# A change to a kernel

A Trainium2 kernel in Tile for eight cores. Each change is traced through the code before it is run; then its result is given, and at the end why.

## The inputs

From the reference program:

~~~python
kernel_name = 'mk_conv_seq_d2_conv_nchw128_r2_b4e403'
~~~

The reference program's inputs, by name, type and shape, before any split over the cores:

~~~text
x: bfloat16 [16, 64, 64, 64]
L0_conv_w1: bfloat16 [64, 64, 3, 3]
L0_conv_b1: bfloat16 [64]
L0_conv_w2: bfloat16 [64, 64, 3, 3]
L0_conv_b2: bfloat16 [64]
L1_conv_qkv_w: bfloat16 [192, 64]
L1_conv_o1_w: bfloat16 [64, 64]
L1_conv_o2_w: bfloat16 [64, 64]
L1_conv_kln_w: bfloat16 [8, 1, 8]
L1_conv_kln_b: bfloat16 [8, 1, 8]
L1_conv_vln_w: bfloat16 [8, 1, 8]
L1_conv_vln_b: bfloat16 [8, 1, 8]
~~~

## The kernel

This version passes the check below.

~~~python
import numpy as np
from concourse import mybir, bass
from concourse.masks import make_identity
from concourse.libnrt import PhysicalAddress, get_dma_mask_from_physical, logical_to_physical_core_id
ACTF = mybir.ActivationFunctionType
ALU = mybir.AluOpType
AX = mybir.AxisListType
BF = mybir.dt.bfloat16
F32 = mybir.dt.float32
ENG = mybir.EngineType
def input_shard_spec():
    return {"x": (("core_a", "core_b", "hbm"), None, None, None)}
def kernel(tc, ins, outs):
    nc = tc.nc
    out = outs[0]
    x = ins["x"]
    N = 4096
    idx = np.arange(128)
    eye = np.eye(128, dtype=np.float32)
    same = (idx[:, None] // 8 == idx[None, :] // 8).astype(np.float32)
    hm = (idx[:, None] % 64 // 8 == np.arange(8)[None, :]).astype(np.float32)
    gones = (idx[:, None] // 8 == np.arange(16)[None, :]).astype(np.float32)
    half = (idx[:, None] // 64 == idx[None, :] // 64).astype(np.float32)
    mats = nc.inline_tensor(np.concatenate([eye - same / 8.0, gones, half], axis=1).astype(np.float32))
    msk = nc.inline_tensor(np.concatenate([same[:, :64] / N, same[:, :64], hm], axis=1).astype(np.float32))
    with (
        tc.sbuf_pool(name="sb", bufs=1) as sb,
        tc.sbuf_pool(name="wk", bufs=2) as wk,
        tc.psum_pool(name="pp", bufs=1) as pp,
    ):
        zz = sb.tile([128, 512], BF, name="zz")
        nc.vector.memset(zz[:], 0.0)
        xs = [sb.tile([128, 34, 64], BF, name=f"xs{i}") for i in range(2)]
        nc.gpsimd.dma_start(out=xs[0][64:128, 0:18, :], in_=x[0][:, 31:49, :])
        ident = sb.tile([128, 128], BF, name="ident")
        make_identity(nc, ident[:])
        ident = ident[:]
        wn = sb.tile([128, 576], BF, name="wn")
        nc.sync.dma_start(out=wn[0:64, :], in_=ins["L0_conv_w1"].rearrange("o i a b -> o (i a b)"))
        nc.scalar.dma_start(out=wn[64:128, :], in_=ins["L0_conv_w2"].rearrange("o i a b -> o (i a b)"))
        nc.sync.dma_start(out=xs[0][0:64, 1:18, :], in_=x[0][:, 0:17, :])
        nc.sync.dma_start(out=xs[0][0:64, 18:34, :], in_=x[0][:, 17:33, :])
        nc.scalar.dma_start(out=xs[0][64:128, 18:33, :], in_=x[0][:, 49:64, :])
        nc.sync.dma_start(out=xs[1][0:64, 1:34, :], in_=x[1][:, 0:33, :])
        nc.sync.dma_start(out=xs[1][64:128, 0:33, :], in_=x[1][:, 31:64, :])
        warm = sb.tile([128, 1], F32, name="warm")
        nc.scalar.activation(warm[:], zz[:, 0:1], ACTF.Sqrt)
        bias_h = sb.tile([128, 2], BF, name="bias_h")
        for h in range(2):
            for j in range(2):
                nc.gpsimd.dma_start(out=bias_h[64 * h:64 * h + 64, j:j + 1], in_=ins[f"L0_conv_b{j + 1}"].rearrange("(a b) -> a b", b=1))
        mat = sb.tile([128, 272], BF, name="mat")
        nc.gpsimd.dma_start(out=mat[:], in_=mats[:])
        mk = sb.tile([128, 136], F32, name="mk")
        nc.gpsimd.dma_start(out=mk[:], in_=msk[:])
        qkvw = ins["L1_conv_qkv_w"].rearrange("(h t d) i -> t h d i", t=3, d=8)
        wvk = sb.tile([128, 2, 64], BF, name="wvk")
        lm = sb.tile([128, 2, 64], BF, name="lm")
        on2 = sb.tile([64, 2, 64], BF, name="on2")
        nc.gpsimd.dma_start(out=wvk[0:64, 0, :], in_=qkvw[2])
        nc.gpsimd.dma_start(out=wvk[64:128, 0, :], in_=qkvw[1])
        nc.gpsimd.dma_start(out=lm[0:64, 0, :], in_=ins["L1_conv_o1_w"][:, :])
        nc.gpsimd.dma_start(out=lm[64:128, 0, :], in_=qkvw[0])
        nc.gpsimd.dma_start(out=on2[:, 0, :], in_=ins["L1_conv_o2_w"][:, :])
        kb = sb.tile([64, 2, 64], BF, name="kb")
        for j, n in enumerate(("L1_conv_kln_w", "L1_conv_kln_b")):
            src = ins[n].rearrange("h a d -> a (h d)").broadcast_to((64, 64))
            nc.gpsimd.dma_start(out=kb[:, j, :], in_=src)
        colh = sb.tile([128, 2], BF, name="colh")
        for j, s in enumerate(("w", "b")):
            nc.gpsimd.dma_start(out=colh[0:64, j:j + 1], in_=ins[f"L1_conv_vln_{s}"].rearrange("h a d -> (h d) a"))
            nc.gpsimd.dma_start(out=colh[64:128, j:j + 1], in_=ins[f"L1_conv_kln_{s}"].rearrange("h a d -> (h d) a"))
        XT = [sb.tile([128, 34, 66], BF, name=f"XT{i}") for i in range(2)]
        T = [sb.tile([128, 66, 34], BF, name=f"T{i}") for i in range(2)]
        XF = [sb.tile([128, 32, 64], BF, name=f"XF{i}") for i in range(2)]
        OA = [sb.tile([128, 32, 64], BF, name=f"OA{i}") for i in range(2)]
        stage = [sb.tile([128, 8, 2048], BF, name=f"stage{i}") for i in range(2)]
        for i in range(2):
            nc.vector.memset(xs[i][0:64, 0:1, :], 0.0)
            nc.vector.memset(xs[i][64:128, 33:34, :], 0.0)
            for j in (0, 65):
                nc.vector.memset(XT[i][:, :, j:j + 1], 0.0)
                nc.vector.memset(T[i][:, j:j + 1, :], 0.0)
            nc.vector.memset(T[i][0:64, :, 0:1], 0.0)
            nc.vector.memset(T[i][64:128, :, 33:34], 0.0)
        MT = [sb.tile([128, 128], BF, name=f"MT{i}") for i in range(2)]
        o2bd = sb.tile([128, 128], BF, name="o2bd")
        nc.gpsimd.memset(o2bd[:], 0.0)
        rh = [sb.tile([128, 64], BF, name=f"rh{i}") for i in range(2)]
        centre_t = mat[:, 0:128]
        gones_t = mat[:, 128:144]
        half_t = mat[:, 144:272]
        W1 = sb.tile([128, 9, 64], BF, name="W1")
        W2 = sb.tile([128, 9, 64], BF, name="W2")
        bias = sb.tile([128, 2], F32, name="bias")
        nc.vector.tensor_copy(bias[:, 0:1], bias_h[:, 0:1])
        nc.vector.tensor_scalar(bias[:, 1:2], bias_h[:, 1:2], 1.0 / 3.0, None, op0=ALU.mult)
        def one(tag, shape, dt=F32):
            return pp.tile([128, *shape], dt, name=f"p{tag}", tag=f"p{tag}")
        def pair(n, shape):
            return [one(f"{n}{h}", shape) for h in "ab"]
        def small(n, shape, dt=F32):
            return one(f"s{n}", shape, dt)
        def spin(t, n):
            for _ in range(n):
                nc.tensor.matmul(t[:], zz[:, 0:128], zz[:], start=True, stop=True)
        def weights():
            pz = one("2a", [512])
            spin(pz, 6)
            for n, a, b in ((0, 0, 5), (1, 5, 9)):
                pw = small(n, [8, 128], BF)
                for t in range(a, b):
                    for c in range(2):
                        nc.tensor.transpose(pw[64 * c:64 * c + 64, t - a, :], wn[:, t:t + 568:9], ident)
                nc.scalar.copy(W1[:, a:b, :], pw[:, 0:b - a, 0:64])
                nc.vector.tensor_scalar(W2[:, a:b, :], pw[:, 0:b - a, 64:128], 1.0 / 3.0, None, op0=ALU.mult)
            spin(pz, 1)
            nc.vector.tensor_copy(XT[1][:, :, 1:65], xs[1][:])
            for t in (wvk, lm, on2):
                nc.gpsimd.tensor_copy(t[:, 1, :], t[:, 0, :])
        nc.vector.tensor_copy(XT[0][:, 0:18, 1:65], xs[0][:, 0:18, :])
        nc.vector.tensor_copy(XT[0][:, 18:34, 1:65], xs[0][:, 18:34, :])
        b1 = bias[:, 0:1]
        b2 = bias[:, 1:2]
        def conv1(i, row, rows, n, mid=None):
            ps = pair(n, [16, 32])
            for t in range(9):
                if mid and t == 5:
                    mid()
                dy, dx = divmod(t, 3)
                for r in range(2):
                    for c in range(2):
                        nc.tensor.matmul(
                            ps[r][64 * c:64 * c + 64, 0:rows, :],
                            W1[64 * r:64 * r + 64, t, :],
                            XT[i][64 * r:64 * r + 64, row + dy:row + dy + rows, 32 * c + dx:32 * c + dx + 32],
                            start=(t == 0), stop=(t == 8),
                        )
            return lambda: conv1_out(i, row, rows, ps)
        def conv1_out(i, row, rows, ps):
            for r in range(2):
                lo = 32 * r + row + 1
                for o, s, cs, ci, co in (
                    (0, 0, 128, slice(0, 32), slice(1, 33)),
                    (0, 64, 64, slice(0, 1), slice(33, 34)),
                    (64, 0, 64, slice(31, 32), slice(0, 1)),
                ):
                    dst = T[i][o:o + cs, lo:lo + rows, co]
                    src = ps[r][s:s + cs, 0:rows, ci]
                    if r == 0:
                        nc.scalar.activation(dst, src, ACTF.Relu, bias=b1[s:s + cs], scale=1.0)
                    else:
                        nc.vector.tensor_scalar(dst, src, b1[s:s + cs], 0.0, op0=ALU.add, op1=ALU.max)
        def conv2_mm(i, n, row, rows, res, mid=None):
            ps = pair(n, [16, 32])
            if res:
                for r in range(2):
                    for c in range(2):
                        nc.tensor.matmul(ps[r][64 * c:64 * c + 64, 0:rows, :], ident[:, 64 * c:64 * c + 64], XT[i][:, row + 1:row + 1 + rows, 32 * r + 1:32 * r + 33], start=True, stop=False)
            for t in range(9):
                dy, dx = divmod(t, 3)
                if mid and t in mid:
                    mid[t]()
                for r in range(2):
                    for c in range(2):
                        lo = 32 * c + row + dy
                        nc.tensor.matmul(
                            ps[r][64 * c:64 * c + 64, 0:rows, :],
                            W2[64 * r:64 * r + 64, t, :],
                            T[i][64 * r:64 * r + 64, lo:lo + rows, dx:dx + 32],
                            start=(t == 0 and not res), stop=(t == 8),
                        )
            return ps
        def conv2(i, row, rows, n):
            conv2_out(i, row, rows, conv2_mm(i, n, row, rows, False))
        def conv2_out(i, row, rows, ps, res=False):
            lo = row + 1
            for r in range(2):
                xv = XT[i][:, lo:lo + rows, 32 * r + 1:32 * r + 33]
                if res:
                    nc.scalar.activation(xv, ps[r][:, 0:rows, :], ACTF.Identity, bias=b2, scale=1.0)
                    continue
                nc.vector.scalar_tensor_tensor(out=xv, in0=ps[r][:, 0:rows, :], scalar=b2, in1=xv, op0=ALU.add, op1=ALU.add)
            if row == 0:
                nc.vector.tensor_copy(XT[i][0:64, 33, 1:65], XT[i][64:128, 1, 1:65])
            if row + rows == 32:
                nc.vector.tensor_copy(XT[i][64:128, 0, 1:65], XT[i][0:64, 32, 1:65])
        def conv_last(i, n, row, rows, res=False):
            conv_last_out(i, row, rows, conv2_mm(i, n, row, rows, res), res)
        def conv_last_out(i, row, rows, ps, res=False):
            for r in range(2):
                dst = XF[i][:, row:row + rows, 32 * r:32 * r + 32]
                src = ps[r][:, 0:rows, :]
                if not res:
                    xv = XT[i][:, row + 1:row + 1 + rows, 32 * r + 1:32 * r + 33]
                    nc.vector.scalar_tensor_tensor(out=xv, in0=src, scalar=b2, in1=xv, op0=ALU.add, op1=ALU.add)
                    nc.vector.tensor_scalar(dst, xv, 0.0, None, op0=ALU.max)
                elif r == 0 or res == 2:
                    nc.scalar.activation(dst, src, ACTF.Relu, bias=b2, scale=1.0)
                else:
                    nc.vector.tensor_scalar(dst, src, b2, 0.0, op0=ALU.add, op1=ALU.max)
        def piece(i, conv, row, rows, n):
            if conv == 5:
                conv_last(i, n, row, rows)
            elif conv % 2 == 0:
                conv1(i, row, rows, n)()
            else:
                conv2(i, row, rows, n)
        def conv_round(i, rnd, n):
            conv, k = divmod(rnd, 2)
            piece(i, conv, 16 * k, 16, n)
        WVK = sb.tile([128, 128], BF, name="WVK")
        O1T = sb.tile([64, 64], BF, name="O1T")
        Q = sb.tile([128, 64], F32, name="Q")
        WW = sb.tile([64, 64], F32, name="WW")
        BK = sb.tile([64, 64], BF, name="BK")
        rhc = sb.tile([128, 64], BF, name="rhc")
        col = sb.tile([128, 3], F32, name="col")
        bvm = sb.tile([64, 64], BF, name="bvm")
        def l1_setup(part):
            if part == 0:
                p = small(0, [128])
                nc.tensor.matmul(p[:], wvk[:].rearrange("p a b -> p (a b)"), centre_t, start=True, stop=True)
                nc.scalar.copy(WVK[:], p[:])
                p = small(1, [64])
                nc.tensor.matmul(p[:], on2[:].rearrange("p a b -> p (a b)"), ident[0:64, 0:64], start=True, stop=True)
                nc.scalar.copy(o2bd[0:64, 0:64], p[0:64, :])
                nc.scalar.copy(o2bd[64:128, 64:128], p[64:128, :])
            elif part == 1:
                p = small(0, [64])
                nc.tensor.matmul(p[0:64, :], lm[0:64, 0, :], ident[0:64, 0:64], start=True, stop=True)
                nc.scalar.copy(O1T[:], p[0:64, :])
                nc.gpsimd.tensor_copy(col[:, 0:2], colh[:])
                nc.gpsimd.tensor_scalar(col[:, 2:3], col[:, 0:1], 1.0 / N, None, op0=ALU.mult)
                for j, dst in ((0, WW), (1, BK)):
                    nc.gpsimd.tensor_tensor(dst[:], kb[:, j, :], mk[0:64, 0:64], op=ALU.mult)
                    nc.gpsimd.tensor_scalar(dst[:], dst[:], col[0:64, 0:1], None, op0=ALU.mult)
                nc.gpsimd.tensor_scalar(bvm[:], mk[0:64, 64:128], col[0:64, 1:2], None, op0=ALU.mult)
                nc.gpsimd.tensor_copy(rhc[0:64, :], ident[0:64, 0:64])
            else:
                p = small(1, [64])
                nc.tensor.matmul(p[64:128, :], bvm[:], O1T[:], start=True, stop=True)
                nc.scalar.copy(Q[64:128, :], p[64:128, :])
                nc.gpsimd.tensor_scalar(rhc[64:128, :], Q[64:128, :], col[64:128, 1:2], None, op0=ALU.mult)
        S, SQ, PK, SD, RR = {}, {}, {}, {}, {}
        def xchunk(i, q):
            return XF[i][:, 8 * q:8 * q + 8, :].rearrange("p a b -> p (a b)")
        def kv_cm(i, q, n, defer=False):
            xf = xchunk(i, q)
            cm = [one(t, [512]) for t in n] if isinstance(n, tuple) else pair(n, [512])
            for h in range(2):
                for c in range(2):
                    nc.tensor.matmul(cm[h][64 * c:64 * c + 64], WVK[64 * h:64 * h + 64, 64 * c:64 * c + 64], xf[64 * h:64 * h + 64, :], start=True, stop=True)
            sq = [wk.tile([128, 512], BF, name="sq", tag="sq", bufs=6) for _ in range(2)]
            nc.scalar.activation(sq[0][:], cm[0][:], ACTF.Square)
            SQ[i, q] = sq
            def second():
                nc.scalar.activation(sq[1][:], cm[1][:], ACTF.Square)
            if defer:
                return second
            second()
        def kv_pk(i, q, n, dve=(0, 0)):
            xf = xchunk(i, q)
            pk = pair(n, [4, 128])
            for s in range(4):
                for h in range(2):
                    for c in range(2):
                        m = 2 * s + c
                        nc.tensor.matmul(pk[h][64 * c:64 * c + 64, s, :], xf[64 * h:64 * h + 64, 64 * m:64 * m + 64], WVK[64 * h:64 * h + 64, :], start=True, stop=True)
            st = S[i, q]
            PK[i, q] = pk
            for h in range(2):
                if dve is None:
                    continue
                if dve[h]:
                    nc.vector.tensor_copy(st[:, 4 * h:4 * h + 4, 0:64], pk[h][:, :, 0:64])
                else:
                    nc.scalar.copy(st[:, 4 * h:4 * h + 4, 0:64], pk[h][:, :, 0:64])
        def kv_tok(i, q, n):
            xf = xchunk(i, q)
            pk = [one(t, [4, 128]) for t in n] if isinstance(n, tuple) else pair(n, [4, 128])
            for s in range(4):
                for h in range(2):
                    for c in range(2):
                        m = 2 * s + c
                        nc.tensor.matmul(pk[h][64 * c:64 * c + 64, s, :], xf[64 * h:64 * h + 64, 64 * m:64 * m + 64], WVK[64 * h:64 * h + 64, :], start=True, stop=True)
            st = wk.tile([128, 8, 144], BF, name="st", tag="st", bufs=4)
            S[i, q] = st
            sqt = wk.tile([128, 128, 8], BF, name="sqt", tag="sqt", bufs=2)
            for h in range(2):
                nc.scalar.activation(sqt[:, 64 * h:64 * h + 64, :].rearrange("p a d -> p (a d)"), pk[h][:].rearrange("p a b -> p (a b)"), ACTF.Square)
            a1 = wk.tile([128, 128, 4], F32, name="a1", tag="a1", bufs=2)
            nc.gpsimd.tensor_tensor(a1[:], sqt[:, :, 0:4], sqt[:, :, 4:8], op=ALU.add)
            a2 = wk.tile([128, 128, 2], F32, name="a2", tag="a2", bufs=2)
            nc.gpsimd.tensor_tensor(a2[:], a1[:, :, 0:2], a1[:, :, 2:4], op=ALU.add)
            ssq = wk.tile([128, 8, 16], F32, name="ssq", tag="ssq", bufs=2)
            nc.gpsimd.tensor_tensor(ssq[:].rearrange("p a (b o) -> p (a b) o", o=1), a2[:, :, 0:1], a2[:, :, 1:2], op=ALU.add)
            PK[i, q] = pk
            SQ[i, q] = ssq
        def tok_copy(i, q, dve=False):
            for h in range(2):
                cp = nc.vector.tensor_copy if dve and h else nc.scalar.copy
                cp(S[i, q][:, 4 * h:4 * h + 4, 0:128], PK[i, q][h][:])
        def tok_norm(i, q, defer=False):
            return kv_norm(i, q, S[i, q], SQ[i, q][:], None, defer)
        def kv_ss(i, q, n, eng=None, defer=False):
            eng = eng or nc.vector
            ssp = small(n, [8, 16])
            for h in range(2):
                for s in range(4):
                    nc.tensor.matmul(ssp[:, 4 * h + s, :], SQ[i, q][h][:, 128 * s:128 * s + 128], gones_t, start=True, stop=True)
            st = wk.tile([128, 8, 144], BF, name="st", tag="st", bufs=4)
            S[i, q] = st
            return kv_norm(i, q, st, ssp[:], eng, defer)
        def v_copy(i, q):
            for h in range(2):
                nc.scalar.copy(S[i, q][:, 4 * h:4 * h + 4, 0:64], PK[i, q][h][:, :, 0:64])
        def kv_norm(i, q, st, ss, eng=None, defer=False):
            eng = eng or nc.vector
            sd = wk.tile([128, 8, 16], F32, name="sd", tag="sd", bufs=3)
            SD[i] = sd
            nc.scalar.activation(sd[:], ss, ACTF.Sqrt, scale=1.0 / 7.0)
            sde = wk.tile([128, 8, 16], F32, name="sde", tag="sde", bufs=3)
            eng.tensor_scalar(sde[:], sd[:], 1e-5, None, op0=ALU.add)
            pr = wk.tile([128, 8, 8], F32, name="pr", tag="pr", bufs=3)
            eng.tensor_tensor(pr[:], sde[:, :, 0:8], sde[:, :, 8:16], op=ALU.mult)
            rr = wk.tile([128, 8, 8], F32, name="rr", tag="rr", bufs=3)
            def recip():
                nc.vector.reciprocal(rr[:], pr[:])
            def cols():
                nc.gpsimd.tensor_scalar(st[:, :, 136:144], sd[:, :, 0:8], 1e-5, None, op0=ALU.add)
                nc.gpsimd.tensor_tensor(st[:, :, 128:136], rr[:], sde[:, :, 8:16], op=ALU.mult)
            RR[i, q] = rr
            if defer:
                return recip, cols
            recip()
            cols()
        def kv_k(i, q, pool=None):
            st, pk, rr = S[i, q], PK.get((i, q)), RR[i, q]
            if pool:
                kk = st[:, :, 64:128].rearrange("p g (h d) -> p g h d", d=8)
                pool.tensor_tensor(kk, kk, rr[:].rearrange("p g (h o) -> p g h o", o=1).broadcast_to((128, 8, 8, 8)), op=ALU.mult)
                return
            for h in range(2):
                g = slice(4 * h, 4 * h + 4)
                nc.vector.tensor_tensor(
                    st[:, g, 64:128].rearrange("p g (h d) -> p g h d", d=8),
                    pk[h][:, :, 64:128].rearrange("p g (h d) -> p g h d", d=8),
                    rr[:, g, :].rearrange("p g (h o) -> p g h o", o=1).broadcast_to((128, 4, 8, 8)),
                    op=ALU.mult,
                )
        R = {}
        def r_chunk(i, q):
            if q == 0:
                R[i] = small(1, [80])
            for g in range(8):
                st = S[i, q]
                nc.tensor.matmul(R[i][:], st[:, g, 0:128], st[:, g, 64:144], start=(q == 0 and g == 0), stop=(q == 3 and g == 7))
        MM = {}
        def mix_a(i, last):
            Rt = R[i]
            t1 = wk.tile([64, 64], BF, name="t1", tag="t1")
            sv = wk.tile([128, 1], F32, name="sv", tag="sv")
            j8 = wk.tile([128, 8], F32, name="j8", tag="j8")
            o1s = wk.tile([64, 64], BF, name="o1s", tag="o1s")
            nc.scalar.activation(warm[:], last, ACTF.Gelu)
            nc.vector.scalar_tensor_tensor(out=j8[0:64], in0=Rt[0:64, 64:72], scalar=1.0, in1=mk[0:64, 128:136], op0=ALU.mult, op1=ALU.mult, accum_out=sv[0:64, 0:1])
            nc.vector.scalar_tensor_tensor(out=j8[64:128], in0=Rt[64:128, 72:80], scalar=col[64:128, 2:3], in1=mk[64:128, 128:136], op0=ALU.mult, op1=ALU.mult, accum_out=sv[64:128, 0:1])
            nc.vector.tensor_tensor(t1[:], Rt[0:64, 0:64], WW[:], op=ALU.mult)
            nc.vector.tensor_scalar(o1s[:], O1T[:], sv[0:64, 0:1], None, op0=ALU.mult)
            MM[i] = t1, o1s, sv
        def mix_g(i):
            t1, o1s, sv = MM[i]
            G = small(0, [64])
            nc.tensor.matmul(G[64:128, :], t1[:], O1T[:], start=True, stop=False)
            nc.tensor.matmul(G[64:128, :], BK[:], o1s[:], start=False, stop=True)
            nc.vector.scalar_tensor_tensor(out=rh[i][64:128, :], in0=Q[64:128, :], scalar=sv[64:128, 0:1], in1=G[64:128, :], op0=ALU.mult, op1=ALU.add)
        def mix_b(i):
            Mp = small(1, [2, 64])
            lmf = lm[:].rearrange("p a b -> p (a b)")
            nc.tensor.matmul(Mp[:], lmf, rhc[:].rearrange("p (o c) -> p o c", o=1).broadcast_to((128, 2, 64)), start=True, stop=False)
            nc.tensor.matmul(Mp[:], lmf[64:128], rh[i][64:128].rearrange("p (o c) -> p o c", o=1).broadcast_to((64, 2, 64)), start=False, stop=True)
            nc.vector.tensor_tensor(MT[i][:], Mp[:].rearrange("p a b -> p (a b)"), half_t, op=ALU.mult)
        G1 = {}
        def u_a(i, lo, n, tag):
            p = one(tag, [512])[:, 0:n]
            x = XF[i][:].rearrange("p a b -> p (a b)")[:, lo:lo + n]
            nc.tensor.matmul(p, MT[i][:], x, start=True, stop=True)
            g1 = wk.tile([128, 512], BF, name="g1", tag="g1", bufs=4)
            nc.scalar.activation(g1[:, 0:n], p, ACTF.Gelu)
            G1[i, lo] = g1
        def u_b(i, lo, n, tag, dve=False):
            p = one(tag, [512])[:, 0:n]
            x = XF[i][:].rearrange("p a b -> p (a b)")[:, lo:lo + n]
            oa = OA[i][:].rearrange("p a b -> p (a b)")[:, lo:lo + n]
            g1 = G1[i, lo][:, 0:n]
            if not dve:
                nc.tensor.matmul(p, ident, x, start=True, stop=False)
            nc.tensor.matmul(p, o2bd[:], g1, start=dve, stop=True)
            if dve:
                u2 = wk.tile([128, 512], F32, name="u2", tag="u2", bufs=2)
                nc.vector.tensor_tensor(u2[:], p, x, op=ALU.add)
                p = u2[:]
            nc.scalar.activation(oa, p, ACTF.Gelu)
        def ship(cc, i, pc, lo, n):
            oa = OA[i][:].rearrange("p a b -> p (a b)")[:, lo:lo + n]
            order = (1, 4, 2, 5, 6, 3, 7)
            for arm in tc.SwitchCoreId([ENG.Pool, ENG.SP], n=128):
                rank = arm.logical % 8
                root_l = arm.logical - rank
                def phys(r):
                    return logical_to_physical_core_id(root_l + r, arm.pa.node_id, trn_type="TRN2")
                root = phys(0)
                rpa = PhysicalAddress.from_phys(root, node_id=arm.pa.node_id)
                base = 7 * (2 * i + pc)
                if rank == 0:
                    cc.wait_entry_barrier(synchronizes=[stage[i][:, 0, lo:lo + n]])
                    def put(eng, img, src):
                        d = out[img].rearrange("c (a h) w -> a c (h w)", a=2)
                        eng.dma_start(out=d[:, :, lo:lo + n], in_=src)
                    put(nc.sync, i, oa)
                    for m, r in enumerate(order):
                        cnt = bin(get_dma_mask_from_physical(phys(r), root)).count("1")
                        cc.wait_inc(cc.sems[base + r - 1], cnt, acquire=[stage[i][:, r, lo:lo + n]])
                        put(nc.gpsimd if n <= 512 and m % 2 == 0 else nc.sync, 2 * r + i, stage[i][:, r, lo:lo + n])
                else:
                    mask = get_dma_mask_from_physical(arm.pa.phys, root)
                    cc.remote_dma(stage[i][:, rank, lo:lo + n], oa, remote_sem=cc.sems[base + rank - 1],
                                  pid=rpa.pnc, routing_id=rpa.rid, dma_engine_mask=mask)
        with tc.collective(replica_groups=[list(range(8))], shared_outs=[stage[0][:], stage[1][:]], sems=35) as cc:
            with tc.manual_schedule(engines={ENG.PE}):
                weights()
                fill = ((0, 0, 8), (0, 8, 12), (0, 20, 12), (1, 0, 12), (1, 12, 8), (1, 20, 12))
                n = 0
                for g in range(5):
                    conv_round(0, 2 * g, n % 3)
                    conv_round(0, 2 * g + 1, (n + 1) % 3)
                    piece(1, *fill[g], (n + 2) % 3)
                    n += 3
                    if g in (2, 3, 4):
                        l1_setup(g - 2)
                conv_round(0, 10, 0)
                piece(1, *fill[5], 1)
            with tc.manual_schedule(engines={ENG.PE, ENG.Activation, ENG.DVE, ENG.Pool}):
                kv_tok(0, 0, 2)
                kv_tok(0, 1, ("s0", "s1"))
                tok_copy(0, 0)
                tok_copy(0, 1)
                conv_round(0, 11, 0)
                tok_norm(0, 0)
                conv_round(1, 4, 1)
                kv_k(0, 0, nc.vector)
                kv_tok(0, 2, 2)
                tok_copy(0, 2, True)
                ev = conv1(1, 16, 16, 0)
                ev()
                tok_norm(0, 1)
                kv_k(0, 1, nc.vector)
                kv_tok(0, 3, ("s0", "1a"))
                r_chunk(0, 0)
                tok_norm(0, 2)
                tok_copy(0, 3)
                kv_k(0, 2, nc.vector)
                ps6 = conv2_mm(1, 2, 0, 16, True)
                conv2_out(1, 0, 16, ps6, True)
                n3 = tok_norm(0, 3, True)
                ps7 = conv2_mm(1, 0, 16, 16, False)
                r_chunk(0, 1)
                r_chunk(0, 2)
                conv2_out(1, 16, 16, ps7)
                n3[0]()
                n3[1]()
                kv_k(0, 3, nc.vector)
                def r3():
                    r_chunk(0, 3)
                    mix_a(0, SD[0][:, 0, 0:1])
                ev = conv1(1, 0, 16, 1, r3)
                mix_g(0)
                ev()
                conv1(1, 16, 16, 2, lambda: mix_b(0))()
                u_a(0, 0, 512, "0a")
                u_a(0, 512, 512, "0b")
                u_a(0, 1024, 512, "s0")
                u_a(0, 1536, 512, "s1")
                psl = conv2_mm(1, 1, 0, 8, False)
                u_b(0, 0, 512, "2a", True)
                u_b(0, 512, 512, "2b", True)
                ship(cc, 0, 0, 0, 1024)
                conv_last_out(1, 0, 8, psl)
                u_b(0, 1024, 512, "s0")
                u_b(0, 1536, 512, "s1")
                ship(cc, 0, 1, 1024, 1024)
                conv_last(1, 0, 8, 8)
                nc.scalar.activation(warm[:], OA[0][:, 31, 63:64], ACTF.Sqrt, scale=0.0)
                kv_cm(1, 0, ("s0", "s1"))
                conv_last(1, 2, 16, 8)
                sq1 = kv_cm(1, 1, 0, True)
                N = {}
                def ss0():
                    N[0] = kv_ss(1, 0, 0, None, True)
                    N[0][0]()
                    N[0][1]()
                    sq1()
                def pk0():
                    kv_pk(1, 0, 2, None)
                    v_copy(1, 0)
                def ss1():
                    N[1] = kv_ss(1, 1, 0, nc.gpsimd, True)
                psl = conv2_mm(1, 1, 24, 8, True, {2: ss0, 6: pk0, 8: ss1})
                kv_k(1, 0)
                conv_last_out(1, 24, 8, psl, 1)
                kv_cm(1, 2, 0)
                N[1][0]()
                N[1][1]()
                kv_pk(1, 1, 2, None)
                kv_k(1, 1)
                sq3 = kv_cm(1, 3, 1, True)
                N[2] = kv_ss(1, 2, 0, None, True)
                N[2][0]()
                sq3()
                v_copy(1, 1)
                kv_pk(1, 2, 0, None)
                r_chunk(1, 0)
                N[3] = kv_ss(1, 3, 0, nc.gpsimd, True)
                v_copy(1, 2)
                kv_k(1, 2)
                N[2][1]()
                N[3][0]()
                N[3][1]()
                r_chunk(1, 1)
                kv_pk(1, 3, 1, None)
                v_copy(1, 3)
                kv_k(1, 3)
                pz = one("2a", [512])
                spin(pz, 2)
                r_chunk(1, 2)
                spin(pz, 2)
                r_chunk(1, 3)
                mix_a(1, S[1, 3][:, 7, 63:64])
                spin(pz, 1)
                mix_g(1)
                spin(pz, 1)
                mix_b(1)
                spin(pz, 1)
                u_a(1, 0, 256, "1a")
                u_a(1, 256, 256, "1b")
                u_b(1, 0, 256, "2a")
                u_b(1, 256, 256, "2b")
                ship(cc, 1, 0, 0, 512)
                u_a(1, 512, 512, "0a")
                u_a(1, 1024, 512, "0b")
                u_b(1, 512, 512, "1a")
                ship(cc, 1, 1, 512, 512)
                u_a(1, 1536, 512, "s0")
                u_b(1, 1024, 512, "1b")
                u_b(1, 1536, 512, "2a")
                ship(cc, 1, 2, 1024, 1024)
~~~

## The check

Each version is built for the chip and then run in the instruction-level simulator with its race detector on. The run must end, and the outputs must be finite and agree with the reference within bounds. A version can fail by a data race, a semaphore race, a deadlock, NaN or inf, wrong values, a read of memory that it has not written, or a refusal by the build. The simulator fills memory that was never written with NaN and refuses most reads of bytes that still belong to an earlier tile. Tile gives a tile its slot at its first write; tiles of one tag take their slots in the order in which the code first writes them, while other ready work may be reordered; a deadlock over slots is found when the kernel is built.

## Change 1, to the kernel above

~~~diff
--- before.py
+++ after.py
@@ -114,7 +114,6 @@
                         nc.tensor.transpose(pw[64 * c:64 * c + 64, t - a, :], wn[:, t:t + 568:9], ident)
                 nc.scalar.copy(W1[:, a:b, :], pw[:, 0:b - a, 0:64])
                 nc.vector.tensor_scalar(W2[:, a:b, :], pw[:, 0:b - a, 64:128], 1.0 / 3.0, None, op0=ALU.mult)
-            spin(pz, 1)
             nc.vector.tensor_copy(XT[1][:, :, 1:65], xs[1][:])
             for t in (wvk, lm, on2):
                 nc.gpsimd.tensor_copy(t[:, 1, :], t[:, 0, :])
@@ -210,7 +209,12 @@
             conv, k = divmod(rnd, 2)
             piece(i, conv, 16 * k, 16, n)
         WVK = sb.tile([128, 128], BF, name="WVK")
-        O1T = sb.tile([64, 64], BF, name="O1T")
+        O1T = sb.tile([128, 64], BF, name="O1T")
+        WQT = sb.tile([128, 64], BF, name="WQT")
+        QB = sb.tile([128, 64], BF, name="QB")
+        KD = sb.tile([128, 64], BF, name="KD")
+        GT = sb.tile([128, 64], BF, name="GT")
+        XQ = sb.tile([128, 2048], BF, name="XQ")
         Q = sb.tile([128, 64], F32, name="Q")
         WW = sb.tile([64, 64], F32, name="WW")
         BK = sb.tile([64, 64], BF, name="BK")
@@ -228,8 +232,12 @@
                 nc.scalar.copy(o2bd[64:128, 64:128], p[64:128, :])
             elif part == 1:
                 p = small(0, [64])
-                nc.tensor.matmul(p[0:64, :], lm[0:64, 0, :], ident[0:64, 0:64], start=True, stop=True)
-                nc.scalar.copy(O1T[:], p[0:64, :])
+                lmf = lm[:].rearrange("p a b -> p (a b)")
+                nc.tensor.matmul(p[:], lmf[0:64], ident[0:64, 0:64], start=True, stop=True)
+                nc.scalar.copy(O1T[:], p[:])
+                p = small(1, [64])
+                nc.tensor.matmul(p[:], lmf[64:128], ident[64:128, 64:128], start=True, stop=True)
+                nc.scalar.copy(WQT[:], p[:])
                 nc.gpsimd.tensor_copy(col[:, 0:2], colh[:])
                 nc.gpsimd.tensor_scalar(col[:, 2:3], col[:, 0:1], 1.0 / N, None, op0=ALU.mult)
                 for j, dst in ((0, WW), (1, BK)):
@@ -239,8 +247,10 @@
                 nc.gpsimd.tensor_copy(rhc[0:64, :], ident[0:64, 0:64])
             else:
                 p = small(1, [64])
-                nc.tensor.matmul(p[64:128, :], bvm[:], O1T[:], start=True, stop=True)
+                nc.tensor.matmul(p[64:128, :], bvm[:], O1T[0:64, :], start=True, stop=True)
                 nc.scalar.copy(Q[64:128, :], p[64:128, :])
+                nc.gpsimd.tensor_copy(QB[64:128, :], Q[64:128, :])
+                nc.gpsimd.tensor_scalar(KD[64:128, :], ident[64:128, 64:128], col[64:128, 1:2], None, op0=ALU.mult)
                 nc.gpsimd.tensor_scalar(rhc[64:128, :], Q[64:128, :], col[64:128, 1:2], None, op0=ALU.mult)
         S, SQ, PK, SD, RR = {}, {}, {}, {}, {}
         def xchunk(i, q):
@@ -363,16 +373,17 @@
             sv = wk.tile([128, 1], F32, name="sv", tag="sv")
             j8 = wk.tile([128, 8], F32, name="j8", tag="j8")
             o1s = wk.tile([64, 64], BF, name="o1s", tag="o1s")
-            nc.scalar.activation(warm[:], last, ACTF.Gelu)
+            if last is not None:
+                nc.scalar.activation(warm[:], last, ACTF.Gelu)
             nc.vector.scalar_tensor_tensor(out=j8[0:64], in0=Rt[0:64, 64:72], scalar=1.0, in1=mk[0:64, 128:136], op0=ALU.mult, op1=ALU.mult, accum_out=sv[0:64, 0:1])
             nc.vector.scalar_tensor_tensor(out=j8[64:128], in0=Rt[64:128, 72:80], scalar=col[64:128, 2:3], in1=mk[64:128, 128:136], op0=ALU.mult, op1=ALU.mult, accum_out=sv[64:128, 0:1])
             nc.vector.tensor_tensor(t1[:], Rt[0:64, 0:64], WW[:], op=ALU.mult)
-            nc.vector.tensor_scalar(o1s[:], O1T[:], sv[0:64, 0:1], None, op0=ALU.mult)
+            nc.vector.tensor_scalar(o1s[:], O1T[0:64, :], sv[0:64, 0:1], None, op0=ALU.mult)
             MM[i] = t1, o1s, sv
         def mix_g(i):
             t1, o1s, sv = MM[i]
             G = small(0, [64])
-            nc.tensor.matmul(G[64:128, :], t1[:], O1T[:], start=True, stop=False)
+            nc.tensor.matmul(G[64:128, :], t1[:], O1T[0:64, :], start=True, stop=False)
             nc.tensor.matmul(G[64:128, :], BK[:], o1s[:], start=False, stop=True)
             nc.vector.scalar_tensor_tensor(out=rh[i][64:128, :], in0=Q[64:128, :], scalar=sv[64:128, 0:1], in1=G[64:128, :], op0=ALU.mult, op1=ALU.add)
         def mix_b(i):
@@ -381,6 +392,39 @@
             nc.tensor.matmul(Mp[:], lmf, rhc[:].rearrange("p (o c) -> p o c", o=1).broadcast_to((128, 2, 64)), start=True, stop=False)
             nc.tensor.matmul(Mp[:], lmf[64:128], rh[i][64:128].rearrange("p (o c) -> p o c", o=1).broadcast_to((64, 2, 64)), start=False, stop=True)
             nc.vector.tensor_tensor(MT[i][:], Mp[:].rearrange("p a b -> p (a b)"), half_t, op=ALU.mult)
+        def mix_q():
+            t1, o1s, sv = MM[1]
+            dsv = wk.tile([128, 64], BF, name="dsv", tag="dsv")
+            nc.vector.scalar_tensor_tensor(out=dsv[64:128], in0=ident[64:128, 64:128], scalar=sv[64:128, 0:1], in1=KD[64:128], op0=ALU.mult, op1=ALU.add)
+            G = small(0, [64])
+            for h in (0, 64):
+                g = G[h:h + 64, :]
+                nc.tensor.matmul(g, BK[:], o1s[:], start=True, stop=False)
+                nc.tensor.matmul(g, t1[:], O1T[0:64, :], start=False, stop=False)
+                nc.tensor.matmul(g, dsv[64:128, :], QB[64:128, :], start=False, stop=True)
+            nc.vector.tensor_copy(GT[:], G[:])
+        def xq(q, tag):
+            p = one(tag, [512])
+            x = xchunk(1, q)
+            for h in (0, 64):
+                nc.tensor.matmul(p[h:h + 64], WQT[h:h + 64, :], x[h:h + 64, :], start=True, stop=True)
+            nc.scalar.copy(XQ[:, 512 * q:512 * q + 512], p[:])
+        UP = {}
+        def u_o(lo, n, tag):
+            p = one(tag, [512])[:, 0:n]
+            x = XF[1][:].rearrange("p a b -> p (a b)")[:, lo:lo + n]
+            for h in (0, 64):
+                nc.tensor.matmul(p[h:h + 64], O1T[h:h + 64, :], x[h:h + 64, :], start=True, stop=False)
+            UP[lo] = p
+        def u_q(lo, n, tag):
+            if lo not in UP:
+                u_o(lo, n, tag)
+            p = UP[lo]
+            for h in (0, 64):
+                nc.tensor.matmul(p[h:h + 64], GT[h:h + 64, :], XQ[h:h + 64, lo:lo + n], start=False, stop=True)
+            g1 = wk.tile([128, 512], BF, name="g1", tag="g1", bufs=4)
+            nc.scalar.activation(g1[:, 0:n], p, ACTF.Gelu)
+            G1[1, lo] = g1
         G1 = {}
         def u_a(i, lo, n, tag):
             p = one(tag, [512])[:, 0:n]
@@ -531,27 +575,28 @@
                 kv_pk(1, 3, 1, None)
                 v_copy(1, 3)
                 kv_k(1, 3)
-                pz = one("2a", [512])
-                spin(pz, 2)
+                nc.scalar.activation(warm[:], S[1, 3][:, 7, 63:64], ACTF.Gelu)
+                xq(0, "0a")
+                xq(1, "0b")
                 r_chunk(1, 2)
-                spin(pz, 2)
+                xq(2, "2a")
+                xq(3, "2b")
                 r_chunk(1, 3)
-                mix_a(1, S[1, 3][:, 7, 63:64])
-                spin(pz, 1)
-                mix_g(1)
-                spin(pz, 1)
-                mix_b(1)
-                spin(pz, 1)
-                u_a(1, 0, 256, "1a")
-                u_a(1, 256, 256, "1b")
+                mix_a(1, None)
+                u_o(0, 256, "1a")
+                u_o(256, 256, "1b")
+                spin(one("s0", [512]), 2)
+                mix_q()
+                u_q(0, 256, "1a")
+                u_q(256, 256, "1b")
                 u_b(1, 0, 256, "2a")
                 u_b(1, 256, 256, "2b")
                 ship(cc, 1, 0, 0, 512)
-                u_a(1, 512, 512, "0a")
-                u_a(1, 1024, 512, "0b")
+                u_q(512, 512, "0a")
+                u_q(1024, 512, "0b")
                 u_b(1, 512, 512, "1a")
                 ship(cc, 1, 1, 512, 512)
-                u_a(1, 1536, 512, "s0")
+                u_q(1536, 512, "s0")
                 u_b(1, 1024, 512, "1b")
                 u_b(1, 1536, 512, "2a")
                 ship(cc, 1, 2, 1024, 1024)
~~~

### Trace

1. The diff, hunk by hunk.
- `weights()`: one `spin(pz, 1)` goes (PSUM tag `p2a`).
- Tiles: `O1T` grows to [128, 64]. New in `sb`: `WQT`, `QB`, `KD`, `GT` ([128, 64] BF) and `XQ` ([128, 2048] BF).
- `l1_setup(1)`: `O1T` is written on 128 partitions from `s0`; `WQT` from `s1`.
- `l1_setup(2)`: `O1T[0:64]` is the operand; Pool writes `QB[64:128]` and `KD[64:128]`.
- `mix_a`, `mix_g`: `last` may be None, and `O1T` is sliced to 0:64.
- New `mix_q`, `xq`, `u_o`, `u_q`; new tag `dsv` in `wk`.
- Tail of image 1: spins, `mix_g(1)`, `mix_b(1)` and `u_a(1, ...)` give way to `xq`, `u_o`, `mix_q`, `u_q` on tags 0a, 0b, 1a, 1b, 2a, 2b, s0.

2. Removed spin. `pz` is still written by `spin(pz, 6)` and is read nowhere. No read depends on the removed matmul. Closed.

3. Space. XQ adds 4096 bytes per partition, the four small tiles 512, and `dsv` 256 over two slots. The largest holders are `stage` (65,536 bytes), `xs`, `XT`, `T`, `XF` and `OA` (about 51 KB together) and `wk` (about 40 KB). The total is near 163 KB of roughly 208 KiB, so the limit is far off.

4. Setup operands. `lmf[0:64]` against `ident[0:64, 0:64]` gives p[(dup, i), o] = o1[o, i], on 128 partitions. `lmf[64:128]` against `ident[64:128, 64:128]` gives WQT[(dup, i), e] = qw[e, i]. The copy half `lm[:, 1, :]` is written by `nc.gpsimd.tensor_copy(t[:, 1, :], t[:, 0, :])` in `weights()`, which comes earlier. Slots: part 0 uses s0 and s1, part 1 uses s0 and s1, part 2 uses s1, and each is drained by a `nc.scalar.copy`. `Q[64:128]` is written before Pool reads it for `QB`. `KD` reads `ident` and `col`, both SBUF, so Pool may take them. Every read has a writer.

5. Does the algebra still hold? The old map was o1·x plus the sum over e of (Q·colb + Q·sv + G)[e, o] times q[e], with q = qw·x. Now `dsv` = ident·sv + KD, which is diag(sv + colb). The product `dsv` with `QB` gives (sv + colb)[e]·Q[e, o], and adding the BK and t1 terms gives the same matrix in `GT`. `xq` forms q and `u_q` adds GT-transposed·q to `u_o`'s o1·x. The halves h = 0 and h = 64 each hold one spatial half of the image, as `half_t` did with its block diagonal. The values agree up to bf16 rounding.

6. Slots in the tail. 0a and 0b were `kv_pk(1, 2, 0)`, drained by `v_copy(1, 2)` and `kv_k(1, 2)`. 2a and 2b were `kv_pk(1, 1, 2)`, drained likewise. 1a and 1b were `kv_pk(1, 3, 1)`, drained by `v_copy(1, 3)` and `kv_k(1, 3)` before `u_o(0, 256, "1a")`. s0 was the ssp of `kv_ss(1, 3, 0, ...)`, read by the Sqrt; then comes the spin tile, then G, then `u_q(1536, 512, "s0")` after GT is copied. s1 holds R[1] until `mix_a`. `u_b(1, 0, 256, "2a")` follows XQ's copy of chunk 2. Does any PE instruction wait on a later one? Each drain stands earlier in the code, and all four engines follow the code's order. No cycle appears.

7. Accumulation bits. `u_o` opens with `start=True` on p[0:64], then on p[64:128]. The Trainium skill's PSUM page says `first_mm` clears by bank and written quadrants, so the second half leaves quadrants 0 and 1 alone. Nothing else is written to 1a or 1b before `u_q(0, ...)` and `u_q(256, ...)`. `XQ[:, lo:lo + n]` is written by the four `xq` copies. The sums are right.

8. `UP` and `G1`. For lo = 0 and 256 the open tile is found; for 512, 1024 and 1536 `u_o` is called inside `u_q`. `u_b` reads `G1[1, lo]` with the same keys. Four g1 buffers serve five u_q calls; the fifth, at 1536, takes the slot of lo = 0, which `u_b(1, 0, ...)` has already read. Closed.

9. Row tiles of the PE array. Which new matmuls share a bank? In `mix_q`, with h = 0: `BK[:]` and `t1[:]` start at partition 0 (K = 64, row tile 0), while `dsv[64:128, :]` against `QB[64:128, :]` has row tile 64. All three write `G[0:64, :]`, one bank and the same quadrants. With h = 64 they write `G[64:128, :]`, again from row tiles 0, 0 and 64.

10. Is there a wait between them? For h = 0 the third matmul may wait on the DVE write of `dsv`, but that wait orders it after DVE, not after the second matmul. For h = 64 all operands are ready: `nc.tensor.matmul(g, t1[:], O1T[0:64, :], ...)` is followed at once by the row-64 matmul into the same `g`. Is queue order enough? The Trainium skill's PSUM page says different row tiles cannot access the same bank at the same time and that software must synchronise them. It reports a collision for two such TensorE writes into one bank and quadrant. Tile gives these two TensorE instructions, which write one tile, queue order only. The tensor engine page has matmuls of one mode in separate row groups overlapping, starts about 4 ns apart, with completion in program order. Completion order does not keep their writes apart.

11. Does the printed old path have this? In `mix_g` both products had K on partitions 0:64. In `mix_b` the row-64 product followed one with K = 128, which occupies all rows, so the two were not row tiles of one mode. `conv1`, `kv_cm` and `kv_pk` send row tile 64·r or 64·h to its own bank, `ps[r]`, `cm[h]` or `pk[h]`. The mixing in `mix_q` is therefore new.

12. The same kind in `xq`, `u_o` and `u_q`: h = 0 uses row tile 0 to p[0:64], h = 64 uses row tile 64 to p[64:128], one bank in different quadrants. AWS's rule as quoted forbids different row tiles in one bank; the reported collision is for the same quadrant. The first meeting on the PE is `xq(0, "0a")`, and the clearest is `mix_q`.

13. Weighing. Slots, values, written bytes and space close. What stays open is two TensorE writes from different row tiles into one bank, with no semaphore between them: possible in `xq` and `u_o`, plain in `mix_q`. The expected result is a PSUM bank conflict reported as a race. The remaining doubt is whether the check's detector follows row tiles.

Verdict before the run: it fails with a data race (chance of passing: 35 in 100).

### Result

The version failed with a data race.

~~~text
concourse.bass_interp.WorkerRaceCondition: Worker process crashed during simulation: 4 (exit code 1)
Worker 4 raised bass_rust.PsumBankConflict: PSUM bank conflict (core 3): PE WRITE(ps0_2734) and the earlier PE WRITE(ps0_2734) both use PSUM bank 1, partitions 0-31, and nothing orders them: the earlier instruction is PE instruction #2630 and engine PE is only synchronized with PE instructions through #2626. PSUM collision: two Tensor Engine matmuls from different row tiles (stationary operands at SBUF partitions 0 and 64, tiling mode 64x64) write the same PSUM bank quadrant (partitions 0-63 and 0-63) without ordering. The PE array runs different row tiles of one tiling mode concurrently; on t [cut]
Prior Instruction I-2736 :  PE Matmult out=[dt.float32@ps0_2734_set:[[64, 64], [1, 64]]] in=[dt.bfloat16@O1T_190_set:[[64, 64], [1, 64]], dt.bfloat16@t1_2715_set:[[64, 64], [1, 64]]] start_tensor_calc=False stop_tensor_calc=False tile_size=(64, 64) tile_position=(0, 0) ldweights=False  layer=timed_kernel
Current Instruction I-2737 :  PE Matmult out=[dt.float32@ps0_2734_set:[[64, 64], [1, 64]]] in=[dt.bfloat16@QB_192_set+4096:[[64, 64], [1, 64]], dt.bfloat16@dsv_2732_set+4096:[[64, 64], [1, 64]]] start_tensor_calc=False stop_tensor_calc=True tile_size=(64, 64) tile_position=(64, 0) ldweights=False  layer=timed_kernel
Prior Instruction Traceback:
File "kernel.py", line 589, in kernel
mix_q()
File "kernel.py", line 403, in mix_q
nc.tensor.matmul(g, t1[:], O1T[0:64, :], start=False, stop=False)
Current Instruction Traceback:
File "kernel.py", line 589, in kernel_kerne
~~~

## Trying a fix

Step 10 found it, though for h = 0 too: I-2736 (`t1`, position (0, 0), #2630) and I-2737 (`QB`/`dsv`, position (64, 0)) both write `ps0_2734`, bank 1, with PE synchronized only through #2626. The repair stacks both products into one K = 128 matmul; within one tile, `mix_q` alone mixes row tiles of one mode per quadrant.

~~~diff
--- before.py
+++ after.py
@@ -250,4 +250,5 @@
                 nc.tensor.matmul(p[64:128, :], bvm[:], O1T[0:64, :], start=True, stop=True)
                 nc.scalar.copy(Q[64:128, :], p[64:128, :])
+                nc.gpsimd.tensor_copy(QB[0:64, :], O1T[0:64, :])
                 nc.gpsimd.tensor_copy(QB[64:128, :], Q[64:128, :])
                 nc.gpsimd.tensor_scalar(KD[64:128, :], ident[64:128, 64:128], col[64:128, 1:2], None, op0=ALU.mult)
@@ -370,5 +371,5 @@
         def mix_a(i, last):
             Rt = R[i]
-            t1 = wk.tile([64, 64], BF, name="t1", tag="t1")
+            t1 = wk.tile([128, 64], BF, name="t1", tag="t1")
             sv = wk.tile([128, 1], F32, name="sv", tag="sv")
             j8 = wk.tile([128, 8], F32, name="j8", tag="j8")
@@ -378,5 +379,5 @@
             nc.vector.scalar_tensor_tensor(out=j8[0:64], in0=Rt[0:64, 64:72], scalar=1.0, in1=mk[0:64, 128:136], op0=ALU.mult, op1=ALU.mult, accum_out=sv[0:64, 0:1])
             nc.vector.scalar_tensor_tensor(out=j8[64:128], in0=Rt[64:128, 72:80], scalar=col[64:128, 2:3], in1=mk[64:128, 128:136], op0=ALU.mult, op1=ALU.mult, accum_out=sv[64:128, 0:1])
-            nc.vector.tensor_tensor(t1[:], Rt[0:64, 0:64], WW[:], op=ALU.mult)
+            nc.vector.tensor_tensor(t1[0:64, :], Rt[0:64, 0:64], WW[:], op=ALU.mult)
             nc.vector.tensor_scalar(o1s[:], O1T[0:64, :], sv[0:64, 0:1], None, op0=ALU.mult)
             MM[i] = t1, o1s, sv
@@ -384,5 +385,5 @@
             t1, o1s, sv = MM[i]
             G = small(0, [64])
-            nc.tensor.matmul(G[64:128, :], t1[:], O1T[0:64, :], start=True, stop=False)
+            nc.tensor.matmul(G[64:128, :], t1[0:64, :], O1T[0:64, :], start=True, stop=False)
             nc.tensor.matmul(G[64:128, :], BK[:], o1s[:], start=False, stop=True)
             nc.vector.scalar_tensor_tensor(out=rh[i][64:128, :], in0=Q[64:128, :], scalar=sv[64:128, 0:1], in1=G[64:128, :], op0=ALU.mult, op1=ALU.add)
@@ -395,12 +396,10 @@
         def mix_q():
             t1, o1s, sv = MM[1]
-            dsv = wk.tile([128, 64], BF, name="dsv", tag="dsv")
-            nc.vector.scalar_tensor_tensor(out=dsv[64:128], in0=ident[64:128, 64:128], scalar=sv[64:128, 0:1], in1=KD[64:128], op0=ALU.mult, op1=ALU.add)
+            nc.vector.scalar_tensor_tensor(out=t1[64:128], in0=ident[64:128, 64:128], scalar=sv[64:128, 0:1], in1=KD[64:128], op0=ALU.mult, op1=ALU.add)
             G = small(0, [64])
             for h in (0, 64):
                 g = G[h:h + 64, :]
-                nc.tensor.matmul(g, BK[:], o1s[:], start=True, stop=False)
-                nc.tensor.matmul(g, t1[:], O1T[0:64, :], start=False, stop=False)
-                nc.tensor.matmul(g, dsv[64:128, :], QB[64:128, :], start=False, stop=True)
+                nc.tensor.matmul(g, t1[:], QB[:], start=True, stop=False)
+                nc.tensor.matmul(g, BK[:], o1s[:], start=False, stop=True)
             nc.vector.tensor_copy(GT[:], G[:])
         def xq(q, tag):
~~~

Each half of `G` now gets one product over all 128 rows, then the `BK` product from row tile 0; no row-64 tile writes it. `conv2_mm` with `res` already follows K = 128 with K = 64 in one bank. The sum is unchanged, `dsv` needs no slots, and image 0 reads only `t1[0:64]`. `xq` and `u_o` ran before `mix_q` unreported, each row tile keeping its own quadrants. The remaining risk is a later fault in `u_q`, or the bf16 bounds. Chance of passing: 88 in 100.

The patched version passed the check.

The pass confirms the cure within the check; the patched version was not run on a chip. The `t1` product and the former `dsv` product now share one 128-row contraction, and no order is added. Given up is an early start of the `BK` product, which now follows the matmul that waits for `t1[64:128]`. The try's "though for h = 0 too" adds nothing to step 10: step 10 already says that the `h = 0` wait does not order the third matmul after the second.

## Why change 1 failed

The deciding rule is on the Trainium skill's PSUM page: different row tiles may not write one bank at the same time, and software must order them. Tile adds only queue order between two TensorE instructions that write one tile with no other engine's access to it between them. Before the change `mix_g` made only the `t1` and `BK` products on the PE, both on row tile 0.

A chip would be harmed: that page measured error 1004 at four or more fp32 columns per matmul, and each of these writes 64 columns.

The trace in hindsight. The forecast before the run was right, by the real cause; steps 9 and 10 decided it.

Step 3 is false in "about 51 KB together": the pairs `xs`, `XT`, `T`, `XF` and `OA` hold 43,040 bytes per partition. The `wk` tiles do hold about 40 KB, and the limit of about 208 KiB is still clear.

Step 12 leaned to conflict in `xq` and `u_o`, two row tiles in one bank but different quadrants. The patched version keeps those lines and passes, which settles the checker only. AWS's quoted sentence forbids the bank; the page's measured collision was within one quadrant. On a chip: not run.

The doubt whether the detector follows row tiles is settled: it does.

To carry over. When a change sums products in one PSUM tile, compare the start partitions of the stationary operands: where different row tiles of one tiling mode, here 64-row operands at partitions 0 and 64, write the same quadrants of a bank, queue order does not keep the writes apart. Stacking those terms into one 128-row contraction is one way to remove the pair.
